# A change to a kernel

A Trainium2 kernel in Tile. Each change is traced through the code before it is run; then its result is given, and at the end why.

## The inputs

The reference program's inputs, by name, type and shape:

~~~text
L0_attn_x: float32 [8, 512, 256]
L0_attn_w_disp: float32 [256, 256]
L0_attn_b_disp: float32 [256]
L0_attn_w_val: float32 [256, 256]
L0_attn_b_val: float32 [256]
L0_attn_rel_pos_emb: float32 [32, 16]
L0_attn_w_state: float32 [16, 16]
L0_attn_b_state: float32 [16]
L0_attn_w_strain: float32 [16, 16]
L0_attn_b_strain: float32 [16]
L0_attn_w_state_i: float32 [16, 16]
L0_attn_w_state_j: float32 [16, 16]
L0_attn_w_pos: float32 [16, 16]
L0_attn_w_bond_out: float32 [16, 1]
L0_attn_b_bond_out: float32 [1]
L0_attn_w_damage: float32 [16, 16]
L0_attn_b_damage: float32 [16]
L0_attn_w_damage_out: float32 [16, 1]
L0_attn_b_damage_out: float32 [1]
L0_attn_w_cproj: float32 [256, 256]
L0_attn_b_cproj: float32 [256]
L0_ffn_gate_w: float32 [256, 64]
L0_ffn_gate_b: float32 [64]
L0_ffn_w1: float32 [64, 256, 1024]
L0_ffn_b1: float32 [64, 1024]
L0_ffn_w2: float32 [64, 1024, 256]
L0_ffn_b2: float32 [64, 256]
L1_attn_Wq: float32 [256, 256]
L1_attn_Wk: float32 [256, 256]
L1_attn_Wv: float32 [256, 256]
L1_attn_Wo: float32 [256, 256]
L1_attn_bo: float32 [256]
L1_attn_rel_emb: float32 [17]
L1_ffn_gate_W: float32 [256, 8]
L1_ffn_W1: float32 [8, 256, 128]
L1_ffn_b1: float32 [8, 128]
L1_ffn_W2: float32 [8, 128, 256]
L1_ffn_b2: float32 [8, 256]
L1_ffn_Ws1: float32 [256, 128]
L1_ffn_bs1: float32 [128]
L1_ffn_Ws2: float32 [128, 256]
L1_ffn_bs2: float32 [256]
L1_ffn_route_scale: float32 []
~~~

## The kernel

This version passes the check below. Parts that the changes do not touch are left out, as marked.

~~~python
from contextlib import ExitStack
import concourse.bass as bass
import concourse.tile as tile
from concourse import mybir
from concourse.masks import make_identity
from concourse._compat import with_exitstack
F32 = mybir.dt.float32
I32 = mybir.dt.int32
U32 = mybir.dt.uint32
AF = mybir.ActivationFunctionType
ALU = mybir.AluOpType
AX = mybir.AxisListType
# ... lines 13 to 15 left out
NB = 8
# ... lines 17 to 20 left out
NTOK = NB * T
# ... lines 22 to 73 left out
def l0_ffn(c, w, tag, between=None):
    nc, tc = c.nc, c.tc
    with ExitStack() as ctx:
# ... lines 77 to 99 left out
        token = numbers("token", NB * NT, -NTOK, P, 1)
# ... lines 101 to 111 left out
        with ExitStack() as rc:
# ... lines 113 to 124 left out
            for b in range(NB):
# ... lines 126 to 184 left out
                before = sp.tile([P, NT, NE0], F32, name="before")
# ... lines 186 to 214 left out
                for i in range(NT):
                    for k in range(TOPK0):
                        nc.tensor.matmul(
                            table, lhsT=sits[:, i * TOPK0 + k, :], rhs=value[:, i, k, :, :],
                            start=(b == 0 and i == 0 and k == 0),
                            stop=(b == NB - 1 and i == NT - 1 and k == TOPK0 - 1),
# ... lines 221 to 229 left out
        with ExitStack() as ec:
# ... lines 231 to 275 left out
            for b in range(NB):
# ... lines 277 to 279 left out
def l0_attn(c, w, tag):
    nc, tc = c.nc, c.tc
    with ExitStack() as ctx:
# ... lines 283 to 390 left out
        before = const.tile([P, P], F32, name="before")
# ... lines 392 to 415 left out
        mv = const.tile([P, NB, NT, 2], F32, name="mv")
        rstd = const.tile([P, NB, NT], F32, name="rstd")
        shift = const.tile([P, NB, NT], F32, name="shift")
# ... lines 419 to 439 left out
        def stats(b):
            for i in range(NT):
                st = sp.tile([P, 6], F32, name="st")
                nc.vector.bn_stats(out=st, in_=c.x[b][:, i, :])
                nc.vector.bn_aggr(out=mv[:, b, i, :], in_=st)
        def deviations(b0, b1):
            nc.scalar.activation(rstd[:, b0:b1], mv[:, b0:b1, :, 1], AF.Sqrt, bias=c.eps)
            nc.vector.reciprocal(out=rstd[:, b0:b1], in_=rstd[:, b0:b1])
            nc.vector.scalar_tensor_tensor(
                out=shift[:, b0:b1], in0=mv[:, b0:b1, :, 0], scalar=-1.0, in1=rstd[:, b0:b1], op0=ALU.mult, op1=ALU.mult
            )
        def norm(b):
            xn = rp.tile([P, NT, D], F32, name="xn")
            for i in range(NT):
                nc.scalar.activation(
                    xn[:, i, :], c.x[b][:, i, :], AF.Identity, bias=shift[:, b, i : i + 1], scale=rstd[:, b, i : i + 1]
                )
            row[b] = {
                "xn": xn, "xnT": rp.tile([P, KC, T], F32, name="xnT"), "zT": rp.tile([P, KC, T], F32, name="zT")
            }
# ... lines 460 to 693 left out
        plan = [
            (-14, norm), (-13, turn, 0), (-12, turn, 1), (-12, add_bias), (-11, means, 0), (-10, means, 1),
# ... lines 696 to 706 left out
        for b in range(NB):
            for k, f, *args in plan:
                slots.setdefault(16 * b + k, []).append((f, b, *args))
        for b in range(2, NB):
            slots.setdefault(b + 2, []).append((stats, b))
        slots.setdefault(NB + 2, []).append((deviations, 2, NB))
        with tc.manual_schedule(engines={nc.tensor.engine, nc.vector.engine, nc.scalar.engine, nc.gpsimd.engine}):
            for b in range(2):
                stats(b)
            deviations(0, 2)
            later = []
            for s in range(min(slots), max(slots) + 2):
                if 0 <= s < 16 * NB:
                    unit_add(s // 16, s % 16)
                if 1 <= s <= 16 * NB:
# ... lines 722 to 725 left out
                if 2 <= s <= 16 * NB + 1:
# ... lines 727 to 742 left out
def l1_ffn_consts(c, w, const):
    nc = c.nc
    k = Ctx()
    def load():
# ... lines 747 to 780 left out
        k.token = numbers("token", NB * NT, 0, P, 1)
# ... lines 782 to 790 left out
def l1_ffn(c, k_, tag, keep, cut_row, spread_first):
# ... lines 792 to 794 left out
    NA = NB * NT
    R = (range(0, cut_row), range(cut_row, NB))
    COUNT = [len(r) * NT for r in R]
    TILES = [2 * n + NE1 - 1 for n in COUNT]
    y_d = [keep["dram"].tile([TILES[h] * P, D], F32, name=f"{tag}_y{h}") for h in range(2)]
    xn_d = [keep["dram"].tile([len(R[h]) * T, D], F32, name=f"{tag}_xn{h}") for h in range(2)]
    def stored(b):
        h = int(b >= cut_row)
        b -= R[h].start
        return xn_d[h][b * T : (b + 1) * T, :].rearrange("(i p) d -> p i d", p=P)
    NROW = len(R[0]) * T
    y2_d = keep["dram"].tile([2 * NROW + P, D], F32, name=f"{tag}_y2")
    slot_i = keep["sbuf"].tile([P, NA, 2], I32, name=f"{tag}_slot")
    half = keep["sbuf"].tile([P, NA, 2], F32, name=f"{tag}_half")
    def fetch(b, i, pool):
        got = pool.tile([P, 2, D], F32, name="got")
        for k in range(2):
            nc.gpsimd.indirect_dma_start(
                out=got[:, k, :], out_offset=None, in_=y_d[b >= cut_row][:, :],
# ... lines 814 to 842 left out
        F.wp, F.xp = pool("we", 4), pool("xe", 6)
        ps4, F.ps, F.ps1 = pool("ps4", 4, space=PSUM), pool("ps", 2, space=PSUM), pool("ps1", 1, space=PSUM)
        F.bank = lambda: ps4.tile([P, T], F32, name="m")
    def stats(b, tiles=range(NT)):
        for i in tiles:
            st = F.sp.tile([P, 6], F32, name="st")
            nc.vector.bn_stats(out=st, in_=c.x[b][:, i, :])
            nc.vector.bn_aggr(out=mv[:, b * NT + i, :], in_=st)
    def deviations(b0, b1_):
        a = slice(b0 * NT, b1_ * NT)
        nc.scalar.activation(rstd[:, a], mv[:, a, 1], AF.Sqrt, bias=c.eps)
        if not F.prompt:
            inverses(b0, b1_)
    def inverses(b0, b1_):
        a = slice(b0 * NT, b1_ * NT)
        nc.vector.reciprocal(out=rstd[:, a], in_=rstd[:, a])
        nc.vector.scalar_tensor_tensor(
            out=shift[:, a], in0=mv[:, a, 0], scalar=-1.0, in1=rstd[:, a], op0=ALU.mult, op1=ALU.mult
        )
    def norm(b, tiles=range(NT), to=None):
        if tiles[0] == 0:
            xn[b] = F.rp.tile([P, NT, D], F32, name="xn") if to is None else to
        for i in tiles:
            n = b * NT + i
            nc.scalar.activation(
                xn[b][:, i, :], c.x[b][:, i, :], AF.Identity, bias=shift[:, n : n + 1], scale=rstd[:, n : n + 1]
            )
        if tiles[-1] == NT - 1:
            nc.sync.dma_start(stored(b), xn[b])
        if not F.prompt:
            nc.gpsimd.tensor_tensor(c.x[b], c.x[b], k_.bs2.unsqueeze(1).to_broadcast([P, NT, D]), ALU.add)
    def bias(b, i):
        nc.gpsimd.tensor_tensor(c.x[b][:, i, :], c.x[b][:, i, :], k_.bs2, ALU.add)
    def turn(b, kc):
        if kc == 0:
            n = b % (len(F.held) + 2)
            xnT[b] = F.held[n] if n < len(F.held) else F.rt.tile([P, KC, T], F32, name="xnT")
        m = F.bank()
        for i in range(NT):
            nc.tensor.transpose(m[:, i * P : (i + 1) * P], xn[b][:, i, kc * P : (kc + 1) * P], c.ident)
        (nc.scalar.copy if kc == 0 or F.prompt else nc.vector.tensor_copy)(xnT[b][:, kc, :], m)
    def gate(b):
        h = int(b >= cut_row)
        m = F.bank()[:, : NT * NE1]
        for i in range(NT):
            for kc in range(KC):
                nc.tensor.matmul(
                    m[:, i * NE1 : (i + 1) * NE1], lhsT=xnT[b][:, kc, i * P : (i + 1) * P],
                    rhs=k_.gate_w[:, kc, :], start=(kc == 0), stop=(kc == KC - 1),
                )
        i0 = (b - R[h].start) * NT
        nc.scalar.copy(lgs[h][:, i0 : i0 + NT, :], m.rearrange("p (i e) -> p i e", e=NE1))
        if not F.hold:
            del xnT[b]
    def share(b):
        if b not in xnT:
            xn[b] = F.rp.tile([P, NT, D], F32, name="xn")
            nc.sync.dma_start(xn[b], stored(b))
            yield
            yield
            for kc in range(KC):
                turn(b, kc)
                yield
        m = F.bank()
        for kc in range(KC):
            nc.tensor.matmul(m, lhsT=k_.ws1[:, kc, :], rhs=xnT[b][:, kc, :], start=(kc == 0), stop=(kc == KC - 1))
        del xnT[b]
        hs = F.hp.tile([P, T], F32, name="hs")
        nc.scalar.activation(hs, m, AF.Gelu, bias=k_.bs1)
        yield
        for i2 in range(2):
            m = F.bank()
            for j in range(2):
                i = 2 * i2 + j
                nc.tensor.matmul(
                    m[:, j * D : (j + 1) * D], lhsT=hs[:, i * P : (i + 1) * P], rhs=k_.ws2, start=True, stop=True
                )
            xs = c.x[b][:, 2 * i2 : 2 * i2 + 2, :]
            nc.vector.scalar_tensor_tensor(
                out=xs, in0=m.rearrange("p (j d) -> p j d", j=2), scalar=0.5, in1=xs, op0=ALU.mult, op1=ALU.add
# ... lines 923 to 934 stand in the diff
                turn(b, 0)
                yield
            if b:
                gate(b - 1)
                yield b - 1
            if b < NB:
# ... lines 941 to 953 stand in the diff
    def shares():
        for b in range(NB - cut_row, NB):
            yield from share(b)
    def choose(h):
        t, lg, n_, n0, tiles = part_of[h], lgs[h], COUNT[h], R[h].start * NT, TILES[h]
        wide = [P, n_, NE1]
        a = slice(n0, n0 + n_)
        def new(name, shape, dtype=F32):
            return F.hp.tile(shape, dtype, name=name if COUNT[0] == COUNT[1] else f"{name}{h}")
        yield
        score = new("score", wide)
        nc.scalar.activation(score, lg, AF.Sigmoid)
        nc.vector.tensor_scalar_mul(score, score, k_.rscale)
        revw = k_.rev.unsqueeze(1).to_broadcast(wide)
        top = new("top", [P, 2, n_])
        hot = [new(f"hot_{k}_", wide) for k in range(2)]
        tmp = new("tmp", wide)
        left = score
        for k in range(2):
            nc.vector.tensor_reduce(out=top[:, k, :], in_=left, axis=AX.X, op=ALU.max)
            nc.vector.tensor_tensor(tmp, left, top[:, k, :].unsqueeze(2).to_broadcast(wide), ALU.is_equal)
            yield
            nc.vector.tensor_tensor(tmp, tmp, revw, ALU.mult)
            first = new(f"first_{k}_", [P, n_])
            nc.vector.tensor_reduce(out=first, in_=tmp, axis=AX.X, op=ALU.max)
            yield
            nc.vector.tensor_tensor(hot[k], revw, first.unsqueeze(2).to_broadcast(wide), ALU.is_equal)
            yield
            if k == 0:
                nc.vector.scalar_tensor_tensor(
                    out=left, in0=hot[0], scalar=-3e38, in1=score, op0=ALU.mult, op1=ALU.add
                )
        chosen = new("chosen", wide)
        nc.vector.tensor_tensor(chosen, hot[0], hot[1], ALU.add)
        m = F.bank()[:, : 2 * n_ * NE1].rearrange("p (w i e) -> p w i e", w=2, e=NE1)
        nc.tensor.matmul(m[:, 0], lhsT=k_.ones, rhs=chosen, start=True, stop=True)
        nc.tensor.matmul(m[:, 1], lhsT=k_.earlier, rhs=chosen, start=True, stop=True)
        if not F.prompt:
            yield
        tot = new("tot", wide)
        rank = new("rank", wide)
        nc.vector.tensor_copy(tot, m[:, 0])
        nc.vector.tensor_copy(rank, m[:, 1])
        ts = new("ts", [P, n_])
        nc.vector.tensor_tensor(ts, top[:, 0, :], top[:, 1, :], ALU.add)
        nc.vector.reciprocal(out=ts, in_=ts)
        nc.vector.tensor_scalar_mul(ts, ts, 0.5)
        nc.vector.tensor_tensor(
            half[:, a].rearrange("p i k -> p k i"), top, ts.unsqueeze(1).to_broadcast([P, 2, n_]), ALU.mult
        )
        yield
        def running(u, n, inner, name):
            s = 1
            while s < n:
                v = new(f"{name}{s.bit_length() % 2}_", [P, n, inner])
                nc.vector.tensor_copy(v[:, :s, :], u[:, :s, :])
                nc.vector.tensor_tensor(v[:, s:, :], u[:, s:, :], u[:, : n - s, :], ALU.add)
                u, s = v, 2 * s
                if s in (4, 8) and inner > 1:
                    yield
            sums[name] = u
        sums = {}
        yield from running(tot, n_, NE1, "run")
        run = sums["run"]
        yield
        n_i = new("n_i", [P, NE1], I32)
        nc.vector.tensor_scalar(n_i, run[:, n_ - 1, :], float(P - 1), None, ALU.add)
        nc.vector.tensor_scalar(n_i, n_i, 7, None, ALU.logical_shift_right)
        need = new("need", [P, NE1, 1])
        nc.vector.tensor_copy(need[:, :, 0], n_i)
        yield
        yield from running(need, NE1, 1, "ends")
        ends = sums["ends"][:, :, 0]
        yield
        base = new("base", [P, NE1])
        nc.vector.tensor_tensor(base, ends, need[:, :, 0], ALU.subtract)
        nc.vector.tensor_scalar_mul(base, base, float(P))
        yield
        at = new("at", wide)
        nc.vector.tensor_tensor(at, run, tot, ALU.subtract)
        nc.vector.tensor_tensor(at, at, rank, ALU.add)
        nc.vector.tensor_tensor(at, at, base.unsqueeze(1).to_broadcast(wide), ALU.add)
        yield
        slot = new("slot", [P, n_, 2])
        for k in range(2):
            nc.vector.tensor_tensor(tmp, at, hot[k], ALU.mult)
            nc.vector.tensor_reduce(out=slot[:, :, k], in_=tmp, axis=AX.X, op=ALU.add)
            yield
        nc.vector.tensor_copy(slot_i[:, a], slot)
        cut_i = new("cut_i", [P, 2, n_, 2], I32)
        nc.vector.tensor_scalar(cut_i[:, 0], slot_i[:, a], 7, None, ALU.logical_shift_right)
        nc.vector.tensor_scalar(cut_i[:, 1], slot_i[:, a], P - 1, None, ALU.bitwise_and)
        cut = new("cut", [P, 2, n_ * 2])
        nc.vector.tensor_copy(cut.rearrange("p n (i k) -> p n i k", k=2), cut_i)
        n = NT
        table = new("table", [P, tiles])
        pend, done = [], []
        spread = F.spread and h == 0
        if spread:
            whose_row = new("whose_row", [P, 2 * n_])
            for k in range(2):
                nc.vector.tensor_scalar(
                    whose_row.rearrange("p (i k) -> p i k", k=2)[:, :, k], k_.token[:, :n_], float(k * NROW + 1), None, ALU.add
                )
        def gather_up():
            while pend:
                m = pend.pop()
                if done:
                    nc.vector.tensor_tensor(table, m, table, ALU.add)
                else:
                    nc.vector.tensor_copy(table, m)
                done.append(m)
        for m0 in range(0, 2 * n_, n):
            sits = F.sp.tile([P, n, P], F32, name="sits")
            nc.vector.tensor_tensor(
# ... lines 1069 to 1075 stand in the diff
                value, k_.iota[:, :tiles].unsqueeze(1).to_broadcast([P, n, tiles]),
                cut[:, 0, m0 : m0 + n].unsqueeze(2).to_broadcast([P, n, tiles]), ALU.is_equal,
            )
            if spread:
                tok = whose_row[:, m0 : m0 + n]
                nc.vector.tensor_tensor(value, value, tok.unsqueeze(2).to_broadcast([P, n, tiles]), ALU.mult)
            else:
# ... lines 1083 to 1088 stand in the diff
                nc.tensor.matmul(m, lhsT=sits[:, j, :], rhs=value[:, j, :], start=(j == 0), stop=(j == n - 1))
            pend.append(m)
            if F.prompt:
                gather_up()
        over = new("over", [P, tiles, NE1])
        nc.vector.tensor_tensor(
            over, ends.unsqueeze(1).to_broadcast([P, tiles, NE1]),
            k_.iota[:, :tiles].unsqueeze(2).to_broadcast([P, tiles, NE1]), ALU.is_le,
        )
        whose = new("whose", [P, tiles])
        nc.vector.tensor_reduce(out=whose, in_=over, axis=AX.X, op=ALU.add)
        gather_up()
        yield
        nc.vector.tensor_scalar_min(whose, whose, float(NE1 - 1))
        nc.vector.tensor_scalar(t["off_i"], whose, float(WE), None, ALU.mult)
        pick = new("pick", [NE1, tiles])
        nc.vector.tensor_scalar(pick, whose[:NE1, :], k_.part[:NE1, :], None, ALU.is_equal)
        yield
        if spread:
            behind = new("behind", [P, 1])
            nc.vector.tensor_scalar(behind, k_.part, float(2 * NROW + 1), None, ALU.add)
            nc.vector.tensor_scalar(whose, table, 0.0, behind, ALU.is_equal, ALU.mult)
            nc.vector.scalar_tensor_tensor(
                out=t["to_i"], in0=table, scalar=-1.0, in1=whose, op0=ALU.add, op1=ALU.add
            )
            nc.vector.tensor_scalar(t["tok_i"], t["to_i"], NROW - 1, None, ALU.bitwise_and)
        else:
            nc.vector.tensor_copy(t["tok_i"], table)
        m = F.bank()[:, :tiles]
        nc.tensor.matmul(m, lhsT=k_.b1, rhs=pick, start=True, stop=True)
        nc.vector.tensor_copy(t["b1t"], m)
        yield
    def lists():
        AHEAD = 4
        xe, we, xeT, bk, hh, late = {}, {}, {}, {}, {}, []
        tiles = [(h, j) for h in range(2) for j in range(TILES[h])]
        N = len(tiles)
        for s in range(-AHEAD, N + 2):
            n = s + AHEAD
            if n < N:
                h, j = tiles[n]
                xe[n] = F.xp.tile([P, D], F32, name="xe")
                nc.gpsimd.indirect_dma_start(
                    out=xe[n], out_offset=None, in_=xn_d[h][:, :],
                    in_offset=bass.IndirectOffsetOnAxis(ap=part_of[h]["tok_i"][:, j : j + 1], axis=0),
                )
            if late:
                n, y = late.pop()
                nc.gpsimd.indirect_dma_start(
                    out=y2_d[:, :], out_offset=bass.IndirectOffsetOnAxis(ap=part_of[0]["to_i"][:, n : n + 1], axis=0),
                    in_=y, in_offset=None,
                )
            n = s
            if 0 <= n < N:
                tp = F.ps.tile([P, T], F32, name="tp")
                for kc in range(KC):
                    nc.tensor.transpose(tp[:, kc * P : (kc + 1) * P], xe[n][:, kc * P : (kc + 1) * P], c.ident)
                del xe[n]
                xeT[n] = F.ep.tile([P, D], F32, name="xeT")
                nc.vector.tensor_copy(xeT[n], tp[:, :D])
            n = s - 2
            if 0 <= n < N:
                h, j = tiles[n]
                yp = bk.pop(n)[:, :D]
                nc.tensor.matmul(yp, lhsT=hh.pop(n), rhs=we[n][:, 2 * P : 2 * P + D], start=True, stop=True)
                y = (F.ys if F.spread else F.ep).tile([P, D], F32, name="y")
                nc.vector.tensor_tensor(y, yp, we.pop(n)[:, 2 * P + D :], ALU.add)
                if F.spread and h == 0:
                    late.append((j, y))
                else:
                    nc.sync.dma_start(y_d[h][j * P : (j + 1) * P, :], y)
            n = s - 1
            if 0 <= n < N:
                h, j = tiles[n]
                bk[n] = F.ps1.tile([P, T], F32, name=f"yp{n % 2}")
                hp = bk[n][:, D : D + P]
                for kc in range(KC):
                    nc.tensor.matmul(
                        hp, lhsT=we[n][:, kc * P : (kc + 1) * P], rhs=xeT[n][:, kc * P : (kc + 1) * P],
                        start=(kc == 0), stop=(kc == KC - 1),
# ... lines 1169 to 1185 left out
    F.read = read
    F.fetch, F.add, F.lists, F.choose, F.rows, F.shares, F.share = fetch, add, lists, choose, rows, shares, share
    F.stats, F.deviations, F.inverses, F.norm, F.bias = stats, deviations, inverses, norm, bias
# ... lines 1189 to 1206 left out
def l1_attn(c, w, tag, const, small, end, dram):
# ... lines 1208 to 1216 left out
    mv = const.tile([P, NB, NT, 2], F32, name="mv")
    rstd = const.tile([P, NB, NT], F32, name="rstd")
    shift = const.tile([P, NB, NT], F32, name="shift")
# ... lines 1220 to 1276 left out
    def stats(b, i):
        st = small.tile([P, 6], F32, name="st")
        nc.vector.bn_stats(out=st, in_=c.x[b][:, i, :])
        nc.vector.bn_aggr(out=mv[:, b, i, :], in_=st)
    def deviations(b0, b1):
        nc.scalar.activation(rstd[:, b0:b1], mv[:, b0:b1, :, 1], AF.Sqrt, bias=c.eps)
# ... lines 1283 to 1287 left out
    def norm(b, i):
        nc.scalar.activation(
            xn[:, i, :], c.x[b][:, i, :], AF.Identity, bias=shift[:, b, i : i + 1], scale=rstd[:, b, i : i + 1]
        )
# ... lines 1292 to 1359 left out
    def ahead(new_bank):
        nonlocal bank
        bank = new_bank
        deviations(0, 1)
# ... lines 1364 to 1366 left out
        for i in range(NT):
            norm(0, i)
# ... lines 1369 to 1386 left out
    def rest(new_bank):
        nonlocal bank
        bank = new_bank
        b = NB - 1
# ... lines 1391 to 1404 left out
    def attend(fetch, add_rows, ready, more=None, each=None):
        nonlocal bank
        with ExitStack() as ctx:
# ... lines 1408 to 1417 left out
            groups = [(b, g) for b in range(NB) for g in range(HG)]
# ... lines 1419 to 1425 left out
            def maxima_pe(s, part):
# ... lines 1427 to 1439 left out
                for j, r in heads(pair):
# ... lines 1441 to 1445 left out
                    elif i:
# ... lines 1447 to 1559 left out
            pieces = [(-25 + i // 2, norm, i) for i in range(NT)]
# ... lines 1561 to 1571 left out
            for b in range(ready, NB):
                even = b - b % 2
                s = 32 * even - (61 if b % 2 else 45)
                for i in range(NT):
# ... lines 1576 to 1578 left out
                    put(s + (3, 9, 11, 17)[i], stats, b, i)
                if b == even:
                    put(32 * b - 27, deviations, b, b + 2)
                    put(32 * b - 26, inverses, b, b + 2)
            for b in range(NB):
                for k, f, *args in pieces:
                    if (b or k >= 0) and not (b == NB - 1 and k >= 48):
# ... lines 1586 to 1629 left out
    a.stats, a.deviations, a.inverses = stats, deviations, inverses
    return a
@with_exitstack
def macaron_kernel(ctx, tc, x, l0a, l0f, l1a, l1f, out):
# ... lines 1634 to 1638 left out
    for b in range(NB):
# ... lines 1640 to 1648 left out
    CUT, READY = NB // 2, 2
# ... lines 1650 to 1654 left out
                "sbuf": ctx.enter_context(c.tc.tile_pool(name=f"{tag}_own", bufs=1)),
# ... lines 1656 to 1661 left out
    with c.tc.tile_pool(name="a2_const", bufs=1) as const, c.tc.tile_pool(name="a2_stats", bufs=2) as small:
        a2 = l1_attn(c, l1a, "a2", const, small, end, dram)
        with ExitStack() as k:
# ... lines 1665 to 1667 left out
            def first_rows():
                got, more = {}, None
                for n in range(READY * NT + 2):
# ... lines 1671 to 1677 left out
                    if n >= 2:
                        b, i = (n - 2) // NT, (n - 2) % NT
                        f3.add(b, i, got.pop(n - 2))
                        a2.stats(b, i)
# ... lines 1682 to 1686 left out
                a2.deviations(1, READY)
# ... lines 1688 to 1697 left out
        with c.tc.tile_pool(name="f4_early", bufs=1) as early:
            f4.rt = f4.hp = f4.sp = early
            f4.prompt, f4.bank = True, a2.bank
            def more(put):
                for s, b in ((96, 0), (160, 2), (224, 4)):
                    for i, t in enumerate((-29, -28, -27, -26)):
                        put(s + t, f4.stats, b, (i,))
                    for i, t in enumerate((1, 1, 3, 4)):
                        put(s + t, f4.stats, b + 1, (i,))
                    put(s + 5, f4.deviations, b, b + 2)
                    put(s + 6, f4.inverses, b, b + 2)
                    for e, norms, turns, gate in ((b, (15, 16), (23, 24), 32), (b + 1, (25, 26), (37, 38), 40)):
                        put(s + norms[0], f4.norm, e, (0, 1), a2.xn)
                        put(s + norms[1], f4.norm, e, (2, 3))
# ... lines 1712 to 1726 left out
    with ExitStack() as k:
# ... lines 1728 to 1732 left out
        def last_rows():
            yield from a2.rest(f4.bank)
            for b in (NB - 2, NB - 1):
                f4.stats(b)
                yield
            f4.deviations(NB - 2, NB)
            for b in (NB - 2, NB - 1):
                f4.norm(b)
# ... lines 1741 to 1776 left out
        with in_order(c):
            run_lists(f4, last_rows(), shares(), first_out(), lambda s: 1 + (s > 0))
            for _ in rows_out(CUT, NB):
                pass
_PREFIXES = ("L0_attn_", "L0_ffn_", "L1_attn_", "L1_ffn_")
_OUT = (NB, T, D)
# ... lines 1783 to 1802 left out
~~~

## The check

Each version is built for the chip and then run in the instruction-level simulator with its race detector on. The run must end, and the outputs must be finite and agree with the reference within bounds. A version can fail by a data race, a semaphore race, a deadlock, NaN or inf, wrong values, a read of memory that it has not written, or a refusal by the build. The simulator fills memory that was never written with NaN and refuses most reads of bytes that still belong to an earlier tile. Tile gives a tile its slot at its first write; tiles of one tag take their slots in the order in which the code first writes them, while other ready work may be reordered; a deadlock over slots is found when the kernel is built.

## Change 1, to the kernel above

~~~diff
--- before.py
+++ after.py
@@ -923,12 +923,11 @@
             )
             yield
     def rows():
-        stats(0)
-        deviations(0, 1)
-        norm(0)
-        for b in range(1, cut_row):
+        for b in range(2):
             stats(b)
             deviations(b, b + 1)
+            if b == 0:
+                norm(0)
         yield
         for b in range(NB + 1):
             if b < NB:
@@ -941,13 +940,15 @@
                 turn(b, 1)
                 yield
             if b + 1 < NB:
-                if b < cut_row:
-                    n = len(R[1])
-                    for e in R[1][max(0, b - 1) * n // (cut_row - 1) : b * n // (cut_row - 1)]:
-                        stats(e)
-                if b + 1 == cut_row:
-                    deviations(cut_row, NB)
                 norm(b + 1)
+                e = b + 2
+                if e < cut_row:
+                    stats(e)
+                    deviations(e, e + 1)
+                elif (e - cut_row) % 2 == 0 and e < NB and b < cut_row:
+                    stats(e)
+                    stats(e + 1)
+                    deviations(e, e + 2)
                 yield
             if cut_row <= b < NB:
                 yield from share(b - cut_row)
@@ -1069,7 +1070,6 @@
                 sits, k_.iota.unsqueeze(1).to_broadcast([P, n, P]),
                 cut[:, 1, m0 : m0 + n].unsqueeze(2).to_broadcast([P, n, P]), ALU.is_equal,
             )
-            gather_up()
             yield
             value = F.sp.tile([P, n, tiles], F32, name="value")
             nc.vector.tensor_tensor(
@@ -1083,6 +1083,7 @@
                 vf = value.rearrange("p (i k) j -> p i (k j)", k=2)
                 tok = k_.token[:, m0 // 2 : (m0 + n) // 2]
                 nc.vector.tensor_tensor(vf, vf, tok.unsqueeze(2).to_broadcast([P, n // 2, 2 * tiles]), ALU.mult)
+            gather_up()
             yield
             m = F.bank()[:, :tiles]
             for j in range(n):
~~~

### Trace

1. The diff, hunk by hunk.
 - `rows()` prologue: stats and deviations for b = 0 and 1 only, with `norm(0)` between them. Touches `mv`, `rstd`, `shift`, tag `st`, and `xn[0]`.
 - `rows()` loop: `norm(b + 1)` comes first, then stats and deviations for `e = b + 2`. Below `cut_row` this is one block at a time, above it in pairs. Same buffers, indices b * NT + i.
 - `choose()`: the `gather_up()` after the `sits` write is removed.
 - `choose()`: a `gather_up()` is added after `value` is scaled, before the second yield. Touches `pend`, `done`, `table` and one bank of `F.bank` (tag `m`, pool `ps4` or its substitute).

2. Prologue by hand. Trip b = 0: `stats(0)` writes `mv[:, 0:4]`, `deviations(0, 1)` writes `rstd[:, 0:4]`, and, when `F.prompt` is false, `inverses` writes `shift[:, 0:4]`. Then `norm(0)` reads columns 0 to 3. Trip b = 1: columns 4 to 7 are filled. Every read follows its writer in program order, so Tile tracks it. Nothing is wrong here.

3. Which value does `cut_row` have? The call of `l1_ffn` is left out. The printed lines give `CUT, READY = NB // 2, 2`, so CUT = 4, and `rows_out(CUT, NB)` names the rows whose second part is awaited. In the spread branch `NROW - 1` serves as a bit mask, which needs `NROW = cut_row * T` to be a power of two. T is NT * P = 512, since `L0_attn_x` is [8, 512, 256]. So cut_row 4 gives 2048, which fits. The instance driven by `rows()` could in principle be given another value. The name switch `COUNT[0] == COUNT[1]` allows for that. No other constant for a cut is printed.

4. The loop with cut_row = 4, NB = 8.
 - b = 0: `norm(1)` (columns 4 to 7, written in the prologue); e = 2 < 4, so `stats(2)`, `deviations(2, 3)`.
 - b = 1: `norm(2)`; e = 3, so `stats(3)`, `deviations(3, 4)`.
 - b = 2: `norm(3)`; e = 4, (4 - 4) % 2 is 0, 4 < 8, 2 < 4, so stats 4 and 5 and `deviations(4, 6)`.
 - b = 3: `norm(4)`; e = 5, the remainder is 1, nothing.
 - b = 4: `norm(5)`; e = 6, the remainder is 0, 6 < 8, but `b < cut_row` is 4 < 4, false. Nothing is computed.
 - b = 5: `norm(6)`; e = 7, the remainder is 1, nothing.
 - b = 6: `norm(7)`; e = 8, refused by `e < NB`.
 So `stats(6)`, `stats(7)` and `deviations(6, 8)` are never issued by `rows()`.

5. Did the old text issue them? At b = 1 the slice [0:1] gave `stats(4)`, at b = 2 [1:2] gave `stats(5)`, at b = 3 [2:4] gave `stats(6)` and `stats(7)`, and `if b + 1 == cut_row` gave `deviations(4, 8)`. So all of columns 16 to 31 came from the removed block.

6. Could another caller fill columns 24 to 31? The printed outside callers are on `f4`: `more` covers b = 0 to 5 and `last_rows` covers NB - 2 and NB - 1. These belong to f4's own closure, whose `mv`, `rstd` and `shift` are those of that call, unless the left-out lines share them. They also run after attention, too late for `norm(6)` inside an earlier `rows()`. `a2.stats` writes the attention's own `mv`. No printed line supplies f3's blocks 6 and 7 before the read.

7. What happens at the read? `norm(6)` issues `nc.scalar.activation(... bias=shift[:, n : n + 1], scale=rstd[:, n : n + 1])` with n = 24 to 27. Both columns are unwritten under these names. By the Trainium skill's ScalarE page, the engine computes func(scale * in + bias), so both operands are fetched and used for each element. If the bytes served an earlier tile (layer 0 ran before in the same SBUF), the read is refused. If they were never used, the simulator has filled them with NaN. In either case the fault is a read of unwritten memory.

8. Does another cut avoid it? With cut_row = 6: b = 0 to 3 cover 2 to 5, then b = 4 gives e = 6, 4 < 6, stats 6 and 7: complete. With 5: b = 3 gives 5 and 6, and 7 is missing. With 2: b = 0 gives 2 and 3, and at b = 2 the pair 4 and 5 is refused. So among 2, 4, 5 and 6, only 6 is complete. The pairing test `% 2 == 0` has more than one pair to select at 4, where the extra `b < cut_row` removes the second. This is the only doubt left about step 4.

9. The `gather_up` move. Trip 0: `pend` is empty, so there is no work; matmuls fill bank m and it is appended. Trip 1: `sits`, yield, `value`, scaling, then `gather_up()` copies m into `table`, yield, a new bank. Is m read before the next matmul? Yes, `pend.pop()` precedes `m = F.bank()`. The last m is taken by the `gather_up()` after `whose`. With `F.prompt` each m is drained right after `pend.append(m)`, so the moved call finds nothing.

10. Can the longer hold of m close a slot cycle? One yield now lies between the matmuls and the drain. In it other generators may take banks from `ps4`, which has 4. A step of `turn`, `gate` or half of `share` takes one bank each and drains it in the same step. The driver `run_lists` is left out; for one or two steps per yield the four banks need not all be held at once.

11. Other buffers: the reordered `stats` use rotating `st` with reader and writer adjacent. The norms still run in order 0 to 7, so tags `xn` and `xnT` keep their first-write order. `norm` adds `bs2` to `c.x[b]` after it. Stats of e = b + 2 read `c.x[e]` before `norm(e)` alters it, which holds for 2 to 5.

12. Weighing. The bank hold is a remote risk. With the printed CUT of 4, the missing pair 6 and 7 is met on every schedule: `norm(6)` reads `shift` and `rstd` that no line has written. Only an unseen cut of 6 would save it. The forecast is a read of memory that was not written, met at block 6's normalisation.

Verdict before the run: it reads memory that it has not written, or goes out of bounds (chance of passing: 33 in 100).

### Result

The version read memory that it had not written, or went out of bounds.

~~~text
RuntimeError: Attempt to read data for sbuf tensor f3_shift_15359 (id: 2073) accessed memory that's potentially conflicting with
  - dk0_5015 (line 430, id: 770)
  - b1_10554 (line 86, id: 1343)
~~~

## Trying a fix

Steps 4 and 7 found it: the message's `f3_shift_15359` (id 2073) is the operand that `norm` reads unwritten; `dk0_5015` and `b1_10554` are earlier owners of its bytes. `b < cut_row` drops the last group, and step 8's odd cuts need a clamped end.

~~~diff
--- before.py
+++ after.py
@@ -946,8 +946,9 @@
                     stats(e)
                     deviations(e, e + 1)
-                elif (e - cut_row) % 2 == 0 and e < NB and b < cut_row:
-                    stats(e)
-                    stats(e + 1)
-                    deviations(e, e + 2)
+                elif (e - cut_row) % 2 == 0 and e < NB:
+                    e1 = min(e + 2, NB)
+                    for n in range(e, e1):
+                        stats(n)
+                    deviations(e, e1)
                 yield
             if cut_row <= b < NB:
~~~

With cut 4 the trip b = 4 now fills blocks 6 and 7 before `norm(6)` at b = 5; an odd cut ends with block 7 alone. Every block thus gets its statistics before its norm, and before `bs2` is added to it. The extra work takes only `st` slots and no bank. A hidden fault could remain in the later `gather_up()`, which holds a bank across one yield; with four banks that seems unlikely. Chance of passing: 82 in 100.

The patched version passed the check.

The pass bears out the cure: the last group's statistics are now written ahead of `norm`, and no part of the change is given up. The patched version was not run on a chip. Cut 4 in the forecast is only likely, since the call of `l1_ffn` is left out. The clamped end acts only where `NB - cut_row` is odd, so the run need not have exercised it. "step 8's odd cuts" is inexact: step 8 names one, 5. The later `gather_up()` passed with the rest, not alone.

## Why change 1 failed

The rule that decides comes from the check: bytes must be written under their own tile before they are read. Before the change, `deviations(cut_row, NB)` protected these lines: one call covered all the later blocks, and it stood before their first `norm`. A chip would be harmed: by the code, the blocks left out would be scaled and shifted by leftover bytes (not run).

The trace in hindsight. The trace's forecast was right. Steps 4 and 5 decided it: the new guard yields one pair where the old slices yielded all four blocks, and both counts hold for a cut of 4. Step 6 is loose where it says that the `f4` callers run after attention: `more` takes `put` and uses `a2.xn`, and `f4.bank` is set to `a2.bank` just before it, so its steps are likely placed within attention; its conclusion does not depend on that.

Step 3 rested on `CUT` without the call of `l1_ffn`, and step 6 on unseen sharing of `mv`, `rstd` and `shift`; the name in the message settles which instance failed. The failure rules out the cut of 6 that step 8 kept open. The patched version fills the blocks for any of the cuts in step 8, so its pass does not single out 4. Step 10 rested on the left-out `run_lists`; the patched version keeps the later `gather_up()`, and no slot deadlock arose at the build or in the simulator.

To carry over. When a change regroups per-block writes into a guarded look-ahead, list for every loop trip the blocks it fills, and check that every block a later line reads, as `norm` does here, is filled before that read.
